# A change to a kernel

A Trainium2 kernel in raw Bass. Each change is traced through the code before it is run; then its result is given, and at the end why.

## The reference

~~~python
import numpy as np
import jax
import jax.numpy as jnp
def _softmax(x, axis=-1):
    return jax.nn.softmax(x, axis=axis)
def _gelu(x):
    return jax.nn.gelu(x, approximate=True)
def _silu(x):
    return jax.nn.silu(x)
def _sigmoid(x):
    return jax.nn.sigmoid(x)
def _layernorm(x, axis=-1, eps=1e-5):
    m = jnp.mean(x, axis=axis, keepdims=True)
    v = jnp.var(x, axis=axis, keepdims=True)
    return (x - m) / jnp.sqrt(v + eps)
def _scatter_add(tgt, idx, src, axis=0):
    return tgt.at[idx].add(src)
def _segment_sum(src, seg, n):
    return jax.ops.segment_sum(src, seg, n)
kernel_name = 'mk_conv_preact_d2_conv_nhwc64_85dc10'
def setup_inputs(seed: int = 0):
    np.random.seed(seed)
    _w = jnp.asarray
    def _rec_inputs():
        import jax
        import jax.numpy as jnp
        _gk = jax.random.key(seed)
        x = -0.000125 + 0.9999 * jax.random.normal(jax.random.fold_in(_gk, 1), (8, 256, 256, 64), jnp.float32)
        return x
    x = _rec_inputs()
    def _L0_conv_setup():
        import jax, jax.numpy as jnp
        import numpy as np
        MODES = 16
        DIMS = 2
        WIDTH = 64
        key = jax.random.key(seed)
        k1, k2, k3, k4 = jax.random.split(key, 4)
        scale = 1.0 / (np.sqrt(2.0) * WIDTH * WIDTH)
        bound = np.sqrt(1.0 / WIDTH)
        x = jax.random.normal(k1, (8, 256, 256, WIDTH), dtype=jnp.float32)
        conv = scale * jax.random.normal(k2, (2, MODES, MODES, WIDTH, WIDTH), dtype=jnp.float32)
        skip_kernel = jax.random.uniform(k3, (WIDTH, WIDTH), minval=-bound, maxval=bound, dtype=jnp.float32)
        skip_bias = jax.random.uniform(k4, (WIDTH,), minval=-bound, maxval=bound, dtype=jnp.float32)
        return {'x': x, 'conv': conv, 'skip_kernel': skip_kernel, 'skip_bias': skip_bias}
    _L0_conv_all = _L0_conv_setup()
    _L0_conv_in = {k: v for k, v in _L0_conv_all.items() if k in ('conv', 'skip_kernel', 'skip_bias', )}
    del _L0_conv_all
    def _L1_conv_setup():
        import jax, jax.numpy as jnp
        import numpy as np
        def _complex_matmul_2d(a, w):
            wr, wi = (w[..., 0], w[..., 1])
            ar, ai = (jnp.real(a), jnp.imag(a))
            out_r = jnp.einsum('bixy,ioxy->boxy', ar, wr) - jnp.einsum('bixy,ioxy->boxy', ai, wi)
            out_i = jnp.einsum('bixy,ioxy->boxy', ai, wr) + jnp.einsum('bixy,ioxy->boxy', ar, wi)
            return out_r + 1j * out_i
        key = jax.random.key(seed)
        ks = jax.random.split(key, 5)
        B, M, N, C, NM = (16, 256, 256, 64, 32)
        x = jax.random.normal(ks[0], (B, M, N, C), dtype=jnp.float32)
        fw_scale = 1.0 / (C * C) ** 0.5 * 0.5
        fw1 = jax.random.normal(ks[1], (C, C, NM, NM, 2), dtype=jnp.float32) * fw_scale
        fw2 = jax.random.normal(ks[2], (C, C, NM, NM, 2), dtype=jnp.float32) * fw_scale
        W = jax.random.normal(ks[3], (C, C), dtype=jnp.float32) * (1.0 / C ** 0.5)
        b = jnp.zeros((C,), dtype=jnp.float32)
        return {'x': x, 'fw1': fw1, 'fw2': fw2, 'W': W, 'b': b}
    _L1_conv_all = _L1_conv_setup()
    _L1_conv_in = {k: v for k, v in _L1_conv_all.items() if k in ('fw1', 'fw2', 'W', 'b', )}
    del _L1_conv_all
    return {
        "x": x,
        "L0_conv_conv": _L0_conv_in["conv"],
        "L0_conv_skip_kernel": _L0_conv_in["skip_kernel"],
        "L0_conv_skip_bias": _L0_conv_in["skip_bias"],
        "L1_conv_fw1": _L1_conv_in["fw1"],
        "L1_conv_fw2": _L1_conv_in["fw2"],
        "L1_conv_W": _L1_conv_in["W"],
        "L1_conv_b": _L1_conv_in["b"],
    }
def reference(x, L0_conv_conv, L0_conv_skip_kernel, L0_conv_skip_bias, L1_conv_fw1, L1_conv_fw2, L1_conv_W, L1_conv_b):
    import jax
    import jax.numpy as jnp
    def _L0_conv_ref(x, conv, skip_kernel, skip_bias):
        import jax, jax.numpy as jnp
        import numpy as np
        MODES = 16
        DIMS = 2
        WIDTH = 64
        spatial = x.shape[-DIMS - 1:-1]
        w = conv[0] + 1j * conv[1]
        x_ft = jnp.fft.rfftn(x, axes=(-3, -2))
        x_ft_trunc = x_ft[..., :MODES, :MODES, :]
        out_trunc = jnp.einsum('bxyi,xyio->bxyo', x_ft_trunc, w)
        out_ft = jnp.zeros(x_ft.shape[:-1] + (WIDTH,), dtype=x_ft.dtype)
        out_ft = out_ft.at[..., :MODES, :MODES, :].set(out_trunc)
        spectral = jnp.fft.irfftn(out_ft, s=spatial, axes=(-3, -2))
        skip = x @ skip_kernel + skip_bias
        return spectral + skip
    def _L1_conv_ref(x, fw1, fw2, W, b):
        import jax, jax.numpy as jnp
        import numpy as np
        def _complex_matmul_2d(a, w):
            wr, wi = (w[..., 0], w[..., 1])
            ar, ai = (jnp.real(a), jnp.imag(a))
            out_r = jnp.einsum('bixy,ioxy->boxy', ar, wr) - jnp.einsum('bixy,ioxy->boxy', ai, wi)
            out_i = jnp.einsum('bixy,ioxy->boxy', ai, wr) + jnp.einsum('bixy,ioxy->boxy', ar, wi)
            return out_r + 1j * out_i
        B, M, N, C = x.shape
        nm = fw1.shape[2]
        O = fw1.shape[1]
        xt = jnp.transpose(x, (0, 3, 1, 2))
        scale_fwd = jnp.sqrt(jnp.asarray(M * N, dtype=jnp.float32))
        x_ft = jnp.fft.rfft2(xt, s=(M, N)) / scale_fwd
        a = x_ft[:, :, :nm, :nm]
        blk1 = _complex_matmul_2d(a, fw1)
        blk2 = _complex_matmul_2d(a, fw2)
        out_ft = jnp.zeros((B, O, N, M // 2 + 1), dtype=x_ft.dtype)
        out_ft = out_ft.at[:, :, :nm, :nm].set(blk1)
        out_ft = out_ft.at[:, :, N - nm:, :nm].set(blk2)
        out = jnp.fft.irfft2(out_ft, s=(N, M))
        scale_bwd = jnp.sqrt(jnp.asarray(N * (M // 2 + 1), dtype=jnp.float32))
        out = out / scale_bwd
        out = jnp.transpose(out, (0, 2, 3, 1))
        res = out @ W + b
        return jax.nn.relu(res + out)
    def _gn(v, G=32, eps=1e-5):
        B_, H_, W_, C_ = v.shape
        g = v.reshape(B_, H_, W_, G, C_ // G)
        m = jnp.mean(g, axis=(1, 2, 4), keepdims=True)
        s = jnp.var(g, axis=(1, 2, 4), keepdims=True)
        return ((g - m) / jnp.sqrt(s + eps)).reshape(v.shape)
    def _ln_c(v, eps=1e-6):
        m = jnp.mean(v, axis=-1, keepdims=True)
        s = jnp.var(v, axis=-1, keepdims=True)
        return (v - m) / jnp.sqrt(s + eps)
    def _ln_t(v, eps=1e-5):
        m = jnp.mean(v, axis=-1, keepdims=True)
        s = jnp.var(v, axis=-1, keepdims=True)
        return (v - m) / jnp.sqrt(s + eps)
    def _to_tokens(v):
        B_, H_, W_, C_ = v.shape
        return v.reshape(B_, H_ * W_, C_)
    def _from_tokens(t, like):
        return t.reshape(like.shape)
    x = x + _L0_conv_ref(_gn(x), L0_conv_conv, L0_conv_skip_kernel, L0_conv_skip_bias)
    x = x + _L1_conv_ref(_gn(x), L1_conv_fw1, L1_conv_fw2, L1_conv_W, L1_conv_b)
    return x
_drawn_inputs = setup_inputs
def setup_inputs(seed=0):
    import zlib
    import numpy as np
    out = dict(_drawn_inputs(seed))
    spreads = {'L1_conv_b': (0.0, 0.1)}
    factors = {'L0_conv_conv': 200.0, 'L1_conv_fw1': 200.0, 'L1_conv_fw2': 200.0, 'L1_conv_W': 200.0}
    for name, (base, spread) in spreads.items():
        noise = np.random.default_rng([zlib.crc32(name.encode()), seed]).standard_normal(out[name].shape)
        drawn = base * np.exp(spread * noise) if base else spread * noise
        out[name] = jnp.asarray(drawn.astype(out[name].dtype))
    for name, factor in factors.items():
        out[name] = (out[name] * factor).astype(out[name].dtype)
    return out
~~~

## The kernel

This version passes the check below. Parts that the changes do not touch are left out, as marked.

~~~python
from contextlib import ExitStack
import numpy as np
import concourse.bass as bass
from concourse import mybir
F32 = mybir.dt.float32
F16 = mybir.dt.float16
ALU = mybir.AluOpType
ACT = mybir.ActivationFunctionType
AX = mybir.AxisListType
N = 256
C = 64
P = 128
HALVES = N // P
K0 = 16
K1 = 32
EPS = 1e-5
CW = 16
# ... lines 18 to 20 left out
KC = 4
OH = C // 2
class Memory:
    def __init__(self, nc):
        self.nc, self.stack = nc, ExitStack()
    def sb(self, name, shape, dt=F32):
        return self.stack.enter_context(self.nc.sbuf_tensor(name, shape, dt))
    def ps(self, name, shape, dt=F32):
        return self.stack.enter_context(self.nc.psum_tensor(name, shape, dt))
    def sem(self, name):
        return self.stack.enter_context(self.nc.semaphore(name))
# ... lines 32 to 35 left out
def load_constants(nc, pairs):
    with Memory(nc) as m:
        landed = m.sem("constants_landed")
        with nc.Block() as block:
            @block.sync
            def _(sp):
                for dst, src in pairs:
                    sp.dma_start(dst, src).then_inc(landed, 16)
                sp.wait_ge(landed, 16 * len(pairs))
def pass_1(nc, B, x, modes_x, gram, rows_dft, cols_dft, eye):
    with Memory(nc) as m:
        stage = [[m.sb(f"stage{s}_{i}", [P, CW, C]) for i in range(QUADS)] for s in range(2)]
        parts = [m.sb(f"parts{s}", [P, QUADS, CW, 2 * C], F16) for s in range(2)]
        rows = [m.sb(f"rows{i}", [P, C, P]) for i in range(2)]
# ... lines 50 to 55 left out
        landed = [[m.sem(f"stage_landed{s}_{i}") for i in range(QUADS)] for s in range(2)]
# ... lines 57 to 67 left out
        block = m.stack.enter_context(nc.Block())
        STEPS = P // CW
# ... lines 70 to 80 left out
        def _(sp):
            with sp.Fori(0, B) as b:
                for t in range(STEPS):
                    for i in range(QUADS):
                        hh, blk = divmod(i, 2)
                        sp.wait_ge(low, (b * STEPS + t) * QUADS + i + 1)
                        sp.dma_start(
                            stage[t % 2][i][:, :, :],
                            x[bass.ds(b, 1), hh * P:(hh + 1) * P, blk * P + t * CW:blk * P + (t + 1) * CW, :]
                            .rearrange("o h w c -> h (o w) c")).then_inc(landed[t % 2][i], 16)
# ... lines 91 to 93 left out
        def _(act):
            def split(b, t, i):
                act.wait_ge(landed[t % 2][i], 16 * (b * (STEPS // 2) + t // 2 + 1))
                if i == 0:
                    act.wait_ge(parts_used, b * STEPS + t + 1)
                nc.scalar.activation(parts[t % 2][:, i, :, 0:C], stage[t % 2][i][:, :, :], ACT.Copy).then_inc(high, 1)
            def take_rows(b, parity, t, lag):
                act.wait_ge(rows_ready, 2 * (b * STEPS + t) + 1)
# ... lines 102 to 118 left out
            def store_modes(b, last):
                act.wait_ge(modes_taken, 2 * b + 4)
                for q in range(2):
                    dst = modes_x[b:b + 1] if last else modes_x[bass.ds(b, 1), :, :, :, :]
# ... lines 123 to 154 left out
        def _(dve):
# ... lines 156 to 163 left out
            def split(b, t, i):
                dve.wait_ge(high, (b * STEPS + t) * QUADS + i + 1)
# ... lines 166 to 168 left out
            def take_rows(b, parity, t, lag):
                dve.wait_ge(rows_ready, 2 * (b * STEPS + t) + 2)
# ... lines 171 to 182 left out
            def take_gram(b):
                dve.wait_ge(parts_used, (b + 1) * STEPS + 2)
# ... lines 185 to 218 left out
        def _(pe):
            def row_products(b, t, half):
                pe.wait_ge(rows_taken[half], b * STEPS + t + 1)
                v = parts[t % 2]
                n = 0
                for hh in range(HALVES):
                    if half == 0:
                        pe.wait_ge(low, (b * STEPS + t) * QUADS + 2 * (hh + 1) + 2 * QUADS)
# ... lines 227 to 247 left out
            def turn(b, parity, s):
                if s == 0:
                    for i in range(2):
                        pe.wait_ge(rows_taken[i], (b + 1) * STEPS + 1)
# ... lines 252 to 295 left out
def norm_0(nc, B, gram, apply, modes_x, planes_d, x1_modes, fw, fw_first, w):
# ... lines 297 to 300 left out
    xm = x1_modes
    with Memory(nc) as m:
# ... lines 303 to 319 left out
        planes = [m.sb(f"planes{i}", [B * K0, XB, C]) for i in range(2)]
# ... lines 321 to 327 left out
        ps_plane = [m.ps(f"ps_plane{i}", [P, XB, C]) for i in range(2)]
# ... lines 329 to 351 left out
        plane_ready = m.sem("plane_ready")
        plane_taken = m.sem("plane_taken")
        plane_split = m.sem("norm_plane_split")
        planes_stored = m.sem("layer_0_planes_stored")
        zeroed = m.sem("plane_zeroed")
# ... lines 357 to 363 stand in the diff
        PIECES = 4 * B
        def piece(t):
            b, q = divmod(t, 4)
            return xm[0:C, b, :, :, :].rearrange("c x r y -> c (x r y)")[:, q * 512:(q + 1) * 512]
        def pieces_of(bank):
            return range(bank * PIECES // BANKS, (bank + 1) * PIECES // BANKS)
        def plane_slots(t):
            plane, q = divmod(t, K0 // XB)
            return [plane_parts[:, plane, part, q * XB:(q + 1) * XB, :] for part in range(2)]
        @block.sync
        def _(sp):
            for b in range(B):
                sp.dma_start(xm[0:C, b, :, :, :], modes_x[b]).then_inc(modes_landed, 16)
            for k in range(MODES // MC):
                if k >= 2:
                    sp.wait_ge(mix_ready, (k - 1) * MC // MB)
                for r in range(2):
                    sp.dma_start(
                        weights[k % 2][r * C:(r + 1) * C, :, :],
                        w["conv"][r].rearrange("x y i o -> i (x y) o")[:, k * MC:(k + 1) * MC, :],
                    ).then_inc(weights_landed[k % 2], 16)
            sp.wait_ge(mix_ready, BANKS)
            for f in range(2):
                sp.dma_start(fw_slot(fw_first, f), fw_chunk(fw[f], 0, 0)).then_inc(fw_landed, 16)
            for g in range(2):
                for first, row, plane in ((0, COS_0, g), (1, SIN_0, g + 1)):
                    sp.wait_ge(plane_split, 2 * (plane + 1))
                    for part in range(2):
# ... lines 392 to 401 stand in the diff
        def _(pool):
            nc.gpsimd.memset(zeros[:, :], 0.0).then_inc(zeroed, 1)
            pool.wait_ge(zeroed, 1)
            for d, other in ((slice(0, C), 1), (slice(C, P), 0)):
                nc.gpsimd.memset(apply[d, :, :, :, other], 0.0).then_inc(zeroed, 1)
            pool.wait_ge(zeroed, 3)
            for part in range(2):
                for g in range(2):
                    pool.dma_start(planes_d[:, part, g, K0:K1, COS_0:ROWS, :].rearrange("b y k c -> b y (k c)"),
                                   zeros[:, :]).then_inc(zeros_stored, 16)
            for t in range(6):
                pool.wait_ge(plane_taken, 2 * (t + 1))
                high, low = plane_slots(t)
                nc.gpsimd.tensor_tensor(low, planes[t % 2][:, :, :], high, ALU.subtract).then_inc(plane_split, 1)
            pool.wait_ge(zeros_stored, 16 * 4)
        @block.scalar
        def _(act):
            for b in range(B):
                act.dma_start(xm[C:, b, 0:K0, :, :], modes_x[b, :, 0:K0]).then_inc(modes_landed, 16)
            for n in range(2):
                act.wait_ge(var_ready, n + 1)
                nc.scalar.activation(std[0:P >> n, :], var[0:P >> n, :], ACT.Sqrt).then_inc(std_ready, 1)
                if n == 1:
                    act.wait_ge(centered, 1)
                    for b in range(1, B, 2):
                        v = xm[0:C, b, :, :, :].rearrange("p x r y -> p (x r y)")
                        nc.scalar.activation(v, v, ACT.Copy, scale=rstd[0:C, b:b + 1]).then_inc(x1_ready[1], 1)
# ... lines 429 to 439 left out
                for t in range(6):
# ... lines 441 to 443 left out
                    for dst in (plane_slots(t)[0], planes[t % 2][:, :, :]):
                        nc.scalar.activation(dst, ps_plane[t % 2][0:B * K0, :, :], ACT.Copy).then_inc(plane_taken, 1)
        @block.vector
        def _(dve):
            count = [0]
            def step(ins):
# ... lines 450 to 452 left out
            def norm(n, rows):
# ... lines 454 to 457 left out
                nc.vector.tensor_scalar(var[0:rows, :], var[0:rows, :], 0.0, EPS, ALU.max, ALU.add).then_inc(var_ready, 1)
# ... lines 459 to 464 left out
                nc.vector.scalar_tensor_tensor(out=shift[0:rows, :], in0=means[0:rows, 0, :], scalar=-1.0,
                                               in1=rstd[0:rows, :], op0=ALU.mult, op1=ALU.mult).then_inc(shift_ready, 1)
# ... lines 467 to 469 left out
            for b in range(B):
                ins = nc.vector.tensor_tensor(scratch[:, b, :], products[:, b, :], w["eye_twice"][:, :], ALU.mult)
# ... lines 472 to 475 left out
            nc.vector.tensor_scalar(sums[:, 0, :], xm[:, :, 0, 0, 0], 1 / N, None, ALU.mult).then_inc(sums_ready, 1)
            norm(0, P)
            for b in range(B):
                ins = nc.vector.scalar_tensor_tensor(out=A[:, b, :], in0=w["skip"][:, :], scalar=rstd[:, b:b + 1],
                                                     in1=w["eye_twice"][:, :], op0=ALU.mult, op1=ALU.add)
            ins.then_inc(A_ready, 1)
            for b in range(B):
                for d in range(2):
                    rows = slice(d * C, (d + 1) * C)
                    for r in range(2):
                        src = xm[rows, b, 0:K0, r if d == 0 else 1 - r, 0:K0]
                        dst = mixed_in[rows, :, r, b].rearrange("p (x y) -> p x y", x=K0)
# ... lines 488 to 492 left out
            for d in range(2):
                rows = slice(d * C, (d + 1) * C)
                ins = nc.vector.scalar_tensor_tensor(out=mixed_in[rows, 0, d, :], in0=shift[rows, :], scalar=float(N),
# ... lines 496 to 523 left out
            dve.wait_ge(mix_taken, BANKS)
# ... lines 525 to 533 left out
            for b in range(B):
                for r in range(2):
                    ins = nc.vector.tensor_tensor(xm[0:C, b, 0:K0, r, 0:K0], xm[0:C, b, 0:K0, r, 0:K0],
                                                  S_real[:, r, :, b, :], ALU.add)
            step(ins)
            for b in range(B):
                for r in range(2):
                    ins = nc.vector.scalar_tensor_tensor(out=S_real[:, r, :, b, :], in0=xm[0:C, b, 0:K0, r, 0:K0],
# ... lines 542 to 549 left out
            nc.vector.tensor_scalar(sums[0:C, 0, :], xm[0:C, :, 0, 0, 0], 1 / N, None, ALU.mult).then_inc(sums_ready, 1)
            nc.vector.tensor_scalar(sums[0:C, 1, :], cross_sum[:, :], 1 / N / N, None, ALU.mult).then_inc(sums_ready, 1)
            norm(1, C)
            nc.vector.scalar_tensor_tensor(out=xm[0:C, :, 0, 0, 0], in0=means[0:C, 0, :], scalar=float(-N),
                                           in1=xm[0:C, :, 0, 0, 0], op0=ALU.mult, op1=ALU.add).then_inc(centered, 1)
            dve.wait_ge(centered, 1)
            for b in range(0, B, 2):
                v = xm[0:C, b, :, :, :].rearrange("p x r y -> p (x r y)")
                nc.vector.tensor_scalar(v, v, rstd[0:C, b:b + 1], None, ALU.mult).then_inc(x1_ready[0], 1)
        @block.tensor
        def _(pe):
# ... lines 561 to 624 left out
def mixing_1(nc, B, x1_modes, fw, fw_first, mixed):
    SL = 2
    MG = K1 // 4
    R = 2 * 2 * B
    PASSES = C // OH
    CHUNK_STEPS = PASSES * KC
    BANKS = 4
    TURN = 8
    with Memory(nc) as m:
        weights = [fw_first] + [m.sb(f"fw{i}", [P, OH, KC, 2 * K1]) for i in range(1, SL)]
        blocks = [m.sb(f"blocks{i}", [P, 2, B, 2, K1]) for i in range(KC)]
        out = [m.sb(f"mix_out{i}", [P, MG, KC, 2 * C]) for i in range(2)]
        zeros = m.sb("mix_zeros", [2 * B, K1 // 2 * 2 * C])
        ps = [m.ps(f"mix_ps{i}", [P, MG, 2 * OH]) for i in range(BANKS)]
# ... lines 639 to 645 stand in the diff
        stored_1 = [m.sem(f"mix1_stored_1{i}") for i in range(2)]
        block = m.stack.enter_context(nc.Block())
        CHUNKS_1 = K1 // KC
        LOADS = CHUNKS_1 * PASSES
        def load(eng, f, n):
            chunk, part = divmod(n, PASSES)
            if n >= SL:
                eng.wait_ge(ready, (n - SL + 1) * KC)
            eng.dma_start(fw_slot(weights[n % SL], f), fw_chunk(fw[f], chunk * KC * 2 * K1, part)
                          ).then_inc(landed[n % SL], 16)
        @block.sync
        def _(sp):
            def store(chunk):
                sp.wait_ge(taken, (chunk + 1) * CHUNK_STEPS + BANKS)
                k, q = divmod(chunk * KC, TURN)
                for j in range(4):
                    sp.dma_start(mixed[0, :, :, k, j * MG:(j + 1) * MG, q:q + KC, :].rearrange("b r y q w -> (b r) y (q w)"),
                                 out[chunk % 2][32 * j:32 * j + R // 2, :, :, :].rearrange("p y q w -> p y (q w)"),
                                 ).then_inc(stored_0[chunk % 2], 16)
            sp.sem_inc(landed[0], 32)
            for n in range(1, SL):
                load(sp, 0, n)
            for chunk in range(CHUNKS_1):
                for n in range(chunk * PASSES + SL, (chunk + 1) * PASSES + SL):
                    if n < LOADS:
                        load(sp, 0, n)
                store(chunk)
            for i in range(2):
                sp.wait_ge(stored_0[i], 64 * (CHUNKS_1 // 2) + 1)
        @block.scalar
        def _(act):
            def store(chunk):
                act.wait_ge(taken, (chunk + 1) * CHUNK_STEPS + BANKS)
                for k in range(KC):
                    t, x = divmod(chunk * KC + k, TURN)
                    at, q = K1 // TURN - (x > 0) - t, -x % TURN
                    for j in range(4):
                        act.dma_start(mixed[1, :, :, at, j * MG:(j + 1) * MG, q, :].rearrange("b r y w -> (b r) y w"),
                                      out[chunk % 2][32 * j + R // 2:32 * j + R, :, k, :]).then_inc(stored_1[chunk % 2], 16)
            for n in range(1, SL):
                load(act, 1, n)
            for chunk in range(CHUNKS_1):
                for n in range(chunk * PASSES + SL, (chunk + 1) * PASSES + SL):
                    if n < LOADS:
                        load(act, 1, n)
                store(chunk)
            for i in range(2):
# ... lines 693 to 713 stand in the diff
            with pe.Fori(0, K1 // TURN) as t:
                for i in range(TURN // KC):
                    for part in range(PASSES):
                        n = i * PASSES + part
                        pe.wait_ge(landed[n % SL], 32 * (t * (TURN // KC * PASSES // SL) + n // SL + 1))
# ... lines 719 to 725 stand in the diff
                                    y = MG * j + g
                                    last = nc.tensor.matmul(
                                        ps[step % BANKS][32 * j:32 * j + R, g, :],
                                        blocks[k][:, :, :, :, y].rearrange("p f b r -> p (f b r)"),
                                        weights[n % SL][:, :, k, 2 * y:2 * y + 2],
                                        start=True, stop=True, tile_position=(0, 32 * j))
                            last.then_inc(ready, 1)
        def quadrants():
# ... lines 734 to 755 stand in the diff
ROWS = ROWS_1 + 2 * K0 - 1
S1 = slice(2, P, 4)
C1_AGAIN = slice(3, P, 4)
C0 = slice(0, P, 8)
S0 = slice(1, P - 8, 8)
C1_FIRST = P - 7
def spread(j, n):
    return slice(j, j + 8 * (n - 1) + 1, 8)
PARTS_IN = 8
def relay_part(nc, D, by_channel, n):
    part = slice(n * C // PARTS_IN, (n + 1) * C // PARTS_IN)
    v = by_channel[:, part, :]
    for dst, src in ((v[:, :, S1], D[:, SIN_1:ROWS_1, part]), (v[:, :, C1_AGAIN], D[:, COS_1 + 1:SIN_1, part]),
                     (v[:, :, C0], D[:, COS_0:SIN_0, part]), (v[:, :, S0], D[:, SIN_0:ROWS, part])):
        nc.gpsimd.tensor_copy(dst, src.rearrange("p k c -> p c k"))
    nc.gpsimd.tensor_copy(v[:, :, C1_FIRST], D[:, COS_1, part])
    return nc.gpsimd.tensor_copy(v.rearrange("p c (a e) -> p c a e", e=8)[:, :, :, 4:6],
                          D[:, COS_1 + 1:SIN_1, part].rearrange("p (a e) c -> p c a e", e=2))
PROJECT_SCALE = 1.0 / (N * float(np.sqrt(np.float32(N * (N // 2 + 1)))))
def project_1(nc, B, mixed, planes_d, w, D, by_channel, planes_landed, planes_turned):
    Q = K1 // 4 + 1
# ... lines 777 to 783 stand in the diff
        GH = [m.sb(f"GH{i}", [P, Q, 2, 2, C]) for i in range(2)]
        turned = [m.sb(f"turned{i}", [P, STEP, P]) for i in range(2)]
        out = [m.sb(f"project_out{i}", [P, 2, 2, 2, Q, C], F16) for i in range(2)]
        ps_turn = [m.ps(f"ps_turn{i}", [P, STEP, P]) for i in range(2)]
        ps_out = [m.ps(f"ps_out{i}", [P, STEP, 2, C]) for i in range(4)]
        cleared = m.sem("raw_cleared")
        landed = [m.sem(f"raw_landed{i}") for i in range(2)]
        combined = m.sem("combined")
        summed = m.sem("summed")
        turn_ready = m.sem("turn_ready")
        turn_taken = m.sem("turn_taken")
        out_ready = m.sem("out_ready")
# ... lines 796 to 801 stand in the diff
            return [out[b % 2][:, h, part, :, q:q + STEP, :] for part in range(2)]
        def load(eng, b):
            v = raw[b % 2]
            for f in range(2):
                src = mixed[f, b].rearrange("r x y q w -> (x y) r (q w)")
                eng.dma_start(v[:, f, :, 0:Q - 1, :, :].rearrange("p r k o w -> p r (k o w)"),
# ... lines 808 to 813 stand in the diff
                sp.wait_ge(cleared, b + 1)
# ... lines 815 to 841 stand in the diff
                dve.wait_ge(landed[b % 2], 16 * LOADS * (b // 2 + 1))
                v = raw[b % 2]
                if b >= 1:
                    dve.wait_ge(summed, 2 * b)
                for f in range(2):
# ... lines 847 to 850 left out
            def add_up(b):
                dve.wait_ge(combined, 4 * (b + 1))
                if b >= 2:
                    dve.wait_ge(turn_ready, (b - 1) * STEPS)
# ... lines 855 to 858 left out
            for i in range(2):
                nc.vector.memset(raw[i][:, :, :, Q - 1, :, :].rearrange("p f r o w -> p (f r) (o w)"),
# ... lines 861 to 864 left out
            for b in range(B):
                for s in range(STEPS):
                    n = b * STEPS + s
                    dve.wait_ge(out_high, n + 1)
                    high, low = out_slots(b, s)
                    for g in range(2):
                        last = nc.vector.scalar_tensor_tensor(out=low[:, g], in0=ps_out[n % 4][:, :, g, :],
                                                              scalar=PROJECT_SCALE, in1=high[:, g], op0=ALU.mult,
                                                              op1=ALU.subtract)
                    last.then_inc(out_taken, 1)
# ... lines 875 to 879 left out
        def _(pe):
# ... lines 881 to 892 left out
            for n in range(B * STEPS):
                if n + 1 < B * STEPS:
                    turn(n + 1)
                pe.wait_ge(turn_taken, n + 1)
                if n >= 4:
                    pe.wait_ge(out_taken, n - 3)
                for j in range(STEP):
                    h = (n % STEPS * STEP + j) // Q
                    first = n % STEPS == 0 and j == 0
# ... lines 902 to 907 left out
        @block.scalar
        def _(act):
            def take_turn(n):
                act.wait_ge(turn_ready, n + 1)
                if n >= 2:
                    act.wait_ge(out_ready, n - 1)
                nc.scalar.activation(turned[n % 2][:, :, :], ps_turn[n % 2][:, :, :], ACT.Copy).then_inc(turn_taken, 1)
            take_turn(0)
            for n in range(B * STEPS):
                b, s = divmod(n, STEPS)
                if n + 1 < B * STEPS:
# ... lines 919 to 926 stand in the diff
                    load(act, b + 2)
                act.wait_ge(out_ready, n + 1)
                nc.scalar.activation(out_slots(b, s)[0], ps_out[n % 4][:, :, :, :].rearrange("p j g c -> p g j c"),
                                     ACT.Copy, scale=PROJECT_SCALE).then_inc(out_high, 1)
WB = 128
# ... lines 932 to 947 left out
def pass_2(nc, B, x, y, apply, planes, w, D, by_channel, planes_landed, planes_turned):
    with Memory(nc) as m:
# ... lines 950 to 974 left out
        block = m.stack.enter_context(nc.Block())
# ... lines 976 to 983 left out
        def _(sp):
# ... lines 985 to 990 left out
            def load_planes(b):
                v = planes[bass.ds(b, 1)].rearrange("o q g y k c -> (o q g y) k c")
                sp.wait_ge(planes_turned, PARTS_2 * b)
                sp.dma_start(D[:, :, :], v).then_inc(planes_landed, 16)
            def fill_tiles(b, t):
                sp.wait_ge(col_taken, group_number(b, t, GROUPS_2 - 1) + 3)
                high, low, zero = high_tile[t], low_tile[t], tile_0[t]
                for dst, src in ((low[C1_AGAIN], high[S1]),
# ... lines 999 to 1001 left out
                    sp.dma_start(dst, src).then_inc(tiles_filled, 16)
# ... lines 1003 to 1035 left out
        def _(pool):
            for t in range(BLOCKS):
                nc.gpsimd.memset(tile_0[t][:, :, :, :], 0.0).then_inc(tiles_cleared, 1)
            for b in range(1, B):
                pool.wait_ge(planes_landed, 16 * (b + 1))
                pool.wait_ge(col_ready, group_number(b - 1, BLOCKS - 1, GROUPS_2 - 1) + 1)
                for n in range(PARTS_2):
                    relay_part(nc, D, by_channel, n).then_inc(planes_turned, 1)
        @block.scalar
        def _(act):
# ... lines 1046 to 1076 left out
        def _(dve):
# ... lines 1078 to 1118 left out
        def _(pe):
# ... lines 1120 to 1131 left out
            def columns(b, t, g):
                pe.wait_ge(col_taken, group_number(b, t, g) + 1)
                if t == 0 and g % TURN_GROUPS == 0:
                    pe.wait_ge(planes_turned, PARTS_2 * b + g // TURN_GROUPS + 1)
# ... lines 1136 to 1180 left out
def dft_constants():
# ... lines 1182 to 1200 left out
    rows = parts(np.concatenate([np.cos(a), -np.sin(a[1:])], 0))
# ... lines 1202 to 1224 left out
def prepare(nc, w):
    with Memory(nc) as m:
        done = m.sem("prepared")
        block = m.stack.enter_context(nc.Block())
        @block.vector
        def _(dve):
            project, re, im = w["project"], slice(0, C), slice(C, 2 * C)
            nc.vector.memset(project[:, :, :], 0.0).then_inc(done, 1)
            nc.vector.tensor_scalar(w["bias_n"][:, :], w["bias"][:, :], N / PROJECT_SCALE, None, ALU.mult).then_inc(done, 1)
            dve.wait_ge(done, 2)
            for h, rows, cols in ((0, re, re), (0, im, im), (1, im, re)):
                nc.vector.tensor_tensor(project[rows, h, cols], w["W"][rows, :], w["eye"][rows, rows],
                                        ALU.add).then_inc(done, 1)
            dve.wait_ge(done, 5)
            nc.vector.tensor_scalar(project[re, 1, im], project[re, 0, re], -1.0, None, ALU.mult).then_inc(done, 1)
def two_fourier_layers(nc, x, conv, skip_kernel, skip_bias, fw1, fw2, W, bias, y, tables):
    B = x.shape[0]
# ... lines 1242 to 1245 left out
    with Memory(nc) as m:
# ... lines 1247 to 1268 left out
        with Memory(nc) as mm:
            x1_modes = mm.sb("x1_modes", [P, B, K1, 2, K1])
# ... lines 1271 to 1274 left out
        relayed = (m.sb("planes_in", [P, ROWS, C], F16), m.sb("by_channel", [P, C, P], F16),
                   m.sem("planes_landed"), m.sem("planes_turned"))
# ... lines 1277 to 1294 left out
~~~

## The check

Each version is built for the chip and then run in the instruction-level simulator with its race detector on. The run must end, and the outputs must be finite and agree with the reference within bounds. A version can fail by a data race, a semaphore race, a deadlock, NaN or inf, wrong values, a read of memory that it has not written, or a refusal by the build. The simulator fills memory that was never written with NaN and refuses most reads of bytes that still belong to an earlier tile.

## Change 1, to the kernel above

~~~diff
--- before.py
+++ after.py
@@ -357,7 +357,6 @@
         zeros_stored = m.sem("zeros_stored")
         centered = m.sem("centered")
         x1_ready = [m.sem(f"x1_ready{i}") for i in range(2)]
-        x1_copied = m.sem("x1_copied")
         chain = m.sem("vector_chain")
         block = m.stack.enter_context(nc.Block())
         BANKS = MODES // MB
@@ -392,10 +391,8 @@
                         sp.dma_start(planes_d[:, part, g, 0:K0, row:row + K0 - first, :].rearrange("b y k c -> b y (k c)"),
                                      plane_parts[:, plane, part, first:, :].rearrange("p k c -> p (k c)"),
                                      ).then_inc(planes_stored, 16)
-            for b in range(B):
-                sp.wait_ge(x1_ready[b % 2], b // 2 + 1)
-                sp.dma_start(xm[C:2 * C, b, :, :, :], xm[0:C, b, :, :, :]).then_inc(x1_copied, 16)
-            sp.wait_ge(x1_copied, 16 * B)
+            for i in range(2):
+                sp.wait_ge(x1_ready[i], B // 2)
             sp.wait_ge(planes_stored, 16 * 8)
             sp.wait_ge(fw_landed, 32)
         @block.gpsimd
@@ -639,7 +636,9 @@
         landed = [m.sem(f"fw_landed{i}") for i in range(SL)]
         zeroed = m.sem("zeroed")
         zeros_stored = m.sem("mix_zeros_stored")
-        placed = m.sem("placed")
+        placed_0 = m.sem("placed_0")
+        placed_1 = m.sem("placed_1")
+        zeroed_1 = m.sem("zeroed_1")
         ready = m.sem("mix1_ready")
         taken = m.sem("mix1_taken")
         stored_0 = [m.sem(f"mix1_stored_0{i}") for i in range(2)]
@@ -693,21 +692,22 @@
                 act.wait_ge(stored_1[i], 64 * KC * (CHUNKS_1 // 2) + 1)
         @block.gpsimd
         def _(pool):
+            def place(x):
+                if x >= KC:
+                    pool.wait_ge(ready, x // KC * CHUNK_STEPS - KC + x % KC + 1)
+                nc.gpsimd.tensor_copy(blocks[x % KC][0:C, 0, :, :, :].rearrange("p b r y -> p b (r y)"),
+                                      x1_modes[0:C, :, x, :, :].rearrange("p b r y -> p b (r y)")).then_inc(placed_0, 1)
             for i in range(KC):
-                nc.gpsimd.memset(blocks[i][:, :, :, :, :], 0.0).then_inc(zeroed, 1)
+                nc.gpsimd.memset(blocks[i][0:C, 1, :, :, :], 0.0).then_inc(zeroed, 1)
+                place(i)
             nc.gpsimd.memset(zeros[:, :], 0.0).then_inc(zeroed, 1)
             pool.wait_ge(zeroed, KC + 1)
             for f, x in ((0, K1 // TURN), (1, 0)):
                 for y in (0, K1 // 2):
                     pool.dma_start(mixed[f, :, :, x, y:y + K1 // 2, 0, :].rearrange("b r y w -> (b r) y w"),
                                    zeros[:, :].rearrange("p (y w) -> p y w", w=2 * C)).then_inc(zeros_stored, 16)
-            for x in range(K1):
-                if x >= KC:
-                    pool.wait_ge(ready, x // KC * CHUNK_STEPS - KC + x % KC + 1)
-                for f in range(2):
-                    rows = slice(f * C, (f + 1) * C)
-                    nc.gpsimd.tensor_copy(blocks[x % KC][rows, f, :, :, :].rearrange("p b r y -> p b (r y)"),
-                                          x1_modes[rows, :, x, :, :].rearrange("p b r y -> p b (r y)")).then_inc(placed, 1)
+            for x in range(KC, K1):
+                place(x)
             pool.wait_ge(zeros_stored, 64)
         @block.tensor
         def _(pe):
@@ -719,7 +719,11 @@
                         for k in range(KC):
                             step = n * KC + k
                             if part == 0:
-                                pe.wait_ge(placed, 2 * (t * TURN + i * KC + k + 1))
+                                pe.wait_ge(placed_0, t * TURN + i * KC + k + 1)
+                                pe.wait_ge(placed_1, t * TURN + i * KC + k + 1)
+                                if step < KC:
+                                    pe.wait_ge(zeroed, k + 1)
+                                    pe.wait_ge(zeroed_1, k + 1)
                             pe.wait_ge(taken, t * (TURN * PASSES) + step + 1)
                             for g in range(MG):
                                 for j in range(4):
@@ -734,22 +738,31 @@
             return [slice(32 * j, 32 * j + R) for j in range(4)] if R < 32 else [slice(0, P)]
         @block.vector
         def _(dve):
+            def place(x):
+                nc.vector.tensor_copy(blocks[x % KC][C:, 1, :, :, :].rearrange("p b r y -> p b (r y)"),
+                                      x1_modes[0:C, :, x, :, :].rearrange("p b r y -> p b (r y)")).then_inc(placed_1, 1)
             dve.sem_inc(taken, BANKS)
             for i in range(2):
                 dve.sem_inc(stored_0[i], 1)
                 dve.sem_inc(stored_1[i], 1)
-            with dve.Fori(0, K1 // TURN) as t:
-                for i in range(TURN // KC):
-                    dve.wait_ge(stored_0[i], 64 * t + 1)
-                    dve.wait_ge(stored_1[i], 64 * KC * t + 1)
-                    for part in range(PASSES):
-                        for k in range(KC):
-                            step = (i * PASSES + part) * KC + k
-                            dve.wait_ge(ready, t * (TURN * PASSES) + step + 1)
-                            for rows in quadrants():
-                                last = nc.vector.tensor_copy(out[i][rows, :, k, part * 2 * OH:(part + 1) * 2 * OH],
-                                                             ps[step % BANKS][rows, :, :])
-                            last.then_inc(taken, 1)
+            for i in range(KC):
+                nc.vector.memset(blocks[i][C:, 0, :, :, :], 0.0).then_inc(zeroed_1, 1)
+                place(i)
+            for chunk in range(CHUNKS_1):
+                i = chunk % 2
+                if chunk >= 2:
+                    dve.wait_ge(stored_0[i], 64 * (chunk // 2) + 1)
+                    dve.wait_ge(stored_1[i], 64 * KC * (chunk // 2) + 1)
+                for part in range(PASSES):
+                    for k in range(KC):
+                        step = part * KC + k
+                        dve.wait_ge(ready, chunk * CHUNK_STEPS + step + 1)
+                        for rows in quadrants():
+                            last = nc.vector.tensor_copy(out[i][rows, :, k, part * 2 * OH:(part + 1) * 2 * OH],
+                                                         ps[step % BANKS][rows, :, :])
+                        last.then_inc(taken, 1)
+                        if part == PASSES - 1 and chunk + 1 < CHUNKS_1:
+                            place((chunk + 1) * KC + k)
 COS_1, SIN_1 = 0, K1 + 1
 ROWS_1 = 2 * K1 + 1
 COS_0, SIN_0 = ROWS_1, ROWS_1 + K0
@@ -777,7 +790,8 @@
     STEP = 3
     STEPS = 2 * Q // STEP
     LOADS = 4
-    STORES = 11
+    STORES = 7
+    STORES_LOW = 4
     with Memory(nc) as m:
         raw = [m.sb(f"raw{i}", [P, 2, 2, Q, C, 2]) for i in range(2)]
         T = [m.sb(f"T{f}", [P, Q, 2, C]) for f in range(2)]
@@ -796,6 +810,7 @@
         out_high = m.sem("out_high")
         out_taken = m.sem("out_taken")
         stored = [m.sem(f"planes_stored{i}") for i in range(2)]
+        stored_low = [m.sem(f"planes_stored_low{i}") for i in range(2)]
         block = m.stack.enter_context(nc.Block())
         def out_slots(b, s):
             h, q = divmod(s * STEP, Q)
@@ -808,6 +823,21 @@
                               src[0:P]).then_inc(landed[b % 2], 16)
                 eng.dma_start(v[0:K1, f, :, Q - 1, :, :].rearrange("p r o w -> p r (o w)"),
                               src[P:, :, 0:2 * C]).then_inc(landed[b % 2], 16)
+        def stores(b):
+            v = out[b % 2]
+            dst = planes_d[b].rearrange("q g y k c -> y (q g) (k c)")
+            PX = (Q - 1) * C
+            G, H = (v[:, h, :, :, :, :].rearrange("p q g k c -> p (q g) (k c)") for h in range(2))
+            upper = [
+                (dst[:, :, K1 * C:SIN_1 * C], G[0:K1, :, PX:]),
+                (dst[:, :, SIN_1 * C:SIN_1 * C + PX - C], H[0:K1, :, C:PX]),
+                (dst[:, :, (ROWS_1 - 1) * C:ROWS_1 * C], H[0:K1, :, PX:])]
+            lower = []
+            for g in range(4):
+                upper.append((dst[:, g, 0:4 * PX].rearrange("y (x k) -> x y k", x=4), G[:, g, 0:PX]))
+                lower.append((dst[:, g, SIN_1 * C + PX - C:SIN_1 * C + 4 * PX - C]
+                              .rearrange("y (x k) -> x y k", x=3), H[K1:, g, 0:PX]))
+            return upper, lower
         @block.sync
         def _(sp):
             for b in range(min(B, 2)):
@@ -815,27 +845,23 @@
                 load(sp, b)
             for b in range(B):
                 sp.wait_ge(out_taken, (b + 1) * STEPS)
-                v = out[b % 2]
-                dst = planes_d[b].rearrange("q g y k c -> y (q g) (k c)")
-                PX = (Q - 1) * C
-                G, H = (v[:, h, :, :, :, :].rearrange("p q g k c -> p (q g) (k c)") for h in range(2))
-                stores = [
-                    (dst[:, :, K1 * C:SIN_1 * C], G[0:K1, :, PX:]),
-                    (dst[:, :, SIN_1 * C:SIN_1 * C + PX - C], H[0:K1, :, C:PX]),
-                    (dst[:, :, (ROWS_1 - 1) * C:ROWS_1 * C], H[0:K1, :, PX:])]
-                for g in range(4):
-                    stores.append((dst[:, g, 0:4 * PX].rearrange("y (x k) -> x y k", x=4), G[:, g, 0:PX]))
-                    stores.append((dst[:, g, SIN_1 * C + PX - C:SIN_1 * C + 4 * PX - C]
-                                   .rearrange("y (x k) -> x y k", x=3), H[K1:, g, 0:PX]))
-                for rows, src in stores:
+                for rows, src in stores(b)[0]:
                     sp.dma_start(rows, src).then_inc(stored[b % 2], 16)
             for i in range(min(B, 2)):
                 sp.wait_ge(stored[i], 16 * STORES * ((B - i + 1) // 2))
         @block.gpsimd
         def _(pool):
-            pool.wait_ge(planes_landed, 16)
-            for n in range(PARTS_IN):
-                relay_part(nc, D, by_channel, n).then_inc(planes_turned, 1)
+            for b in range(B):
+                pool.wait_ge(out_taken, (b + 1) * STEPS)
+                for rows, src in stores(b)[1]:
+                    pool.dma_start(rows, src).then_inc(stored_low[b % 2], 16)
+                if b == 2:
+                    pool.wait_ge(planes_landed, 16)
+                if 2 <= b < 2 + PARTS_IN // 2:
+                    for n in range(2 * (b - 2), 2 * (b - 1)):
+                        relay_part(nc, D, by_channel, n).then_inc(planes_turned, 1)
+            for i in range(min(B, 2)):
+                pool.wait_ge(stored_low[i], 16 * STORES_LOW * ((B - i + 1) // 2))
         @block.vector
         def _(dve):
             def combine(b):
@@ -919,8 +945,10 @@
                     take_turn(n + 1)
                 if b >= 2 and s == 0:
                     act.wait_ge(stored[b % 2], 16 * STORES * (b // 2))
+                    act.wait_ge(stored_low[b % 2], 16 * STORES_LOW * (b // 2))
                 if (b, s) == (1, STEPS - 1):
                     act.wait_ge(stored[0], 16 * STORES)
+                    act.wait_ge(stored_low[0], 16 * STORES_LOW)
                     act.dma_start(D[:, :, :], planes_d[0].rearrange("q g y k c -> (q g y) k c")).then_inc(planes_landed, 16)
                 if s == 1 and b + 2 < B:
                     act.wait_ge(combined, 4 * (b + 1))
~~~

### Trace

1. The hunks in order.
 - `norm_0` sems: `x1_copied` goes.
 - `norm_0` sync: the DMAs copying `xm[0:C]` to `xm[C:2*C]` go; `sp` waits `x1_ready[i] >= B // 2`.
 - `mixing_1` sems: `placed` becomes `placed_0`, `placed_1`; `zeroed_1` is new.
 - `mixing_1` gpsimd: it clears only `blocks[i][0:C, 1]` and copies only `blocks[..][0:C, 0]`.
 - `mixing_1` tensor: it waits both placed sems, and both zeroed sems when `step < KC`.
 - `mixing_1` vector: it clears `blocks[i][C:, 0]`, copies `x1_modes[0:C]` into `blocks[..][C:, 1]`, and `dve.Fori` becomes a Python loop over chunks.
 - `project_1` constants: `STORES` 11 to 7, `STORES_LOW = 4`, new `stored_low`.
 - `project_1` helper `stores(b)` returns 7 upper and 4 lower pairs.
 - `project_1` sync issues the upper; gpsimd issues the lower and spreads `relay_part` over batches.
 - `project_1` scalar: two added waits on `stored_low`.

2. Removed copy. With B = 8, the vector loop `range(0, B, 2)` increments `x1_ready[0]` four times and the scalar loop `range(1, B, 2)` increments `x1_ready[1]` four times. `sp` waits 4 on each, so the final value is required and every scaling write has finished before `sp` leaves the block. The removed waits were the partial `x1_ready` ones and `x1_copied`; the latter guarded the copying DMAs, which are gone. Who reads `x1_modes[C:]` afterwards? Both printed `place` functions read `x1_modes[0:C, :, x, :, :]`. Stale rows 64..127 are never consumed in `mixing_1`.

3. Contents of `blocks[k]`, shape [128, 2, 8, 2, 32]. Gpsimd writes rows 0..63: f=1 zero, f=0 data. Vector writes rows 64..127: f=0 zero, f=1 data. These four rectangles cover the tile once and reproduce the old block-diagonal layout, since old rows 64..127 held a copy of rows 0..63. No byte is left unwritten, and no two engines write one byte.

4. Is the shifted vector copy legal? It reads partitions 0..63 and writes 64..127, both starting on a quadrant boundary with 64 rows. It has one SBUF input, so the hang rule for two SBUF inputs in different quadrants does not apply; the Trainium skill's Vector engine page lets an instruction's input and output start quadrants be tracked separately, and a change merely holds it. Dtypes are F32 on both sides, and partitions come from dim 0. Shapes match: [64, 8, 64] each.

5. First use. The PE at t=0, i=0, part=0, k waits `placed_0 >= k+1`, `placed_1 >= k+1`, `zeroed >= k+1`, `zeroed_1 >= k+1`. Gpsimd posts memset 0, place 0, memset 1, place 1 and so on; vector does the same. Each counter has a single producing engine, whose queue is strict FIFO, so the value k+1 names the k-th instruction. The fifth `zeroed` increment (`zeros`) comes after the first four and cannot stand in for one. For later t, `step < KC` repeats the wait on values already reached.

6. Reuse of `blocks`. `CHUNK_STEPS` = 8. Gpsimd place(4) waits `ready >= 8-4+0+1 = 5`, which is step 4, the second-pass matmuls with k=0. Vector places `(chunk+1)*KC + k` after `ready >= chunk*8 + 4 + k + 1`: chunk 0, k=0 waits 5 and places x=4. Middle: chunk 3, k=2 waits 31 and places 18; gpsimd's wait for 18 is 4*8-4+2+1 = 31. Last: chunk 6, k=3 waits 56 and places 31; chunk 7 places nothing. PE's final wait is 3*8+4+3+1 = 32 on both, and both counters reach 32.

7. Could moving copies into the vector loop block it? PE needs `placed_1 >= 5` for chunk 1, which vector posts after evacuating step 4 of chunk 0. That evacuation needs only `ready >= 5`, from PE's earlier work. PE may run four steps ahead on `taken`, initialized to 4, and steps 4 to 7 need no new block. Chunk 2's wait on `stored_0[0]` needs `sp`'s store of chunk 0, gated by `taken >= 12`, which vector reaches at the end of chunk 0. No cycle.

8. Unrolled waits. Chunk 2 waits `stored_0[0] >= 65`: 1 seed plus 4 DMAs of 16. It waits `stored_1[0] >= 257`: 1 plus 16 DMAs of 16. Chunk 7 waits 193 and 769, the counts of three earlier stores on slot 1. A later store on that slot cannot add early, because it needs `taken` from the same chunk. The skipped waits at chunks 0 and 1 asked only for the seed 1. `R` = 32, so `quadrants()` gives one slice, and `step % BANKS` is unchanged because 8 is a multiple of 4. The final waits, 257 and 1025, still equal all increments.

9. The split in `project_1`. Q = 9, PX = 512, STEPS = 6. Upper is 3 + 4 = 7 and lower is 4, matching the constants. Do the two queues write common DRAM elements? In units of C, the upper stores cover 0..32, 32..33, 33..40 and 64..65; the lower ones cover 40..64. They are disjoint. The lower source is 96 partitions of 512 F16 elements, into [3, 32, 512], the same shapes as before. A plain copy on the gpsimd queue is allowed, and the source is SBUF, not PSUM. Whether `planes_d` is F16 stands in left-out lines; the former non-casting HWDGE queue carried these very transfers.

10. Reads of `out`. Gpsimd waits `out_taken >= (b+1)*6`; vector posts it after writing low, having waited `out_high >= n+1`, so both parts are complete. Before overwriting at b=2, s=0, scalar waits `stored[0] >= 112` and `stored_low[0] >= 64`; exactly batch 0's DMAs can supply these, since batch 2's wait for `out_taken >= 18`. At b=7 the thresholds are 336 and 192, three batches each. Vector's low writes follow `out_high`, hence the same waits.

11. The load of `D`. At (1, 5) scalar waits both sems for batch 0 in full, then reads `planes_d[0]`. Gpsimd issues batch 0's lower stores after `out_taken >= 6`, with no earlier wait, so scalar cannot hang. At b=2 gpsimd first issues its stores, then waits `planes_landed >= 16`, already issued at n=11. Relay parts: b=2 gives 0 and 1, b=3 gives 2 and 3, b=4 gives 4 and 5, b=5 gives 6 and 7. All eight are posted in order, and the total of `planes_turned` stays 8.

12. Does relaying delay stores into a deadlock? `relay_part` needs only `D`, so batch 3's stores are late at worst. At the end gpsimd waits `stored_low[i] >= 16*4*4 = 256` for each slot, and `sp` waits 448. All DMA writes are complete before the block ends. The four more semaphores and no new SBUF tiles are small growth.

13. Forecast. No step found an unordered access, missing increment or unwritten byte. The riskiest new access is vector's overwrite of `blocks[k][C:, 1]` while PE may be reading it; `dve.wait_ge(ready, chunk * CHUNK_STEPS + step + 1)` in the second pass closes it. Next comes scalar's load of `planes_d[0]`, closed by `act.wait_ge(stored_low[0], 16 * STORES_LOW)`. The version is expected to pass; the remaining doubt lies in left-out lines.

Verdict before the run: it passes the check (chance of passing: 88 in 100).

### Result

The version passed the check. It also gave the right result on a Trainium2 chip.

## Why change 1 passed

A near version produced NaN or inf:

~~~text
NonfiniteError: planes has 196608 nan elements, 25%
~~~

From that version to this one (the hunks that bear on the fault; 7 others are left out):

~~~diff
--- before.py
+++ after.py
@@ -839,13 +852,13 @@
         @block.gpsimd
         def _(pool):
-            pool.wait_ge(planes_landed, 16)
-            for n in range(PARTS_IN):
-                relay_part(nc, D, by_channel, n).then_inc(planes_turned, 1)
-        @block.gpsimd
-        def _(pool):
             for b in range(B):
                 pool.wait_ge(out_taken, (b + 1) * STEPS)
                 for rows, src in stores(b)[1]:
                     pool.dma_start(rows, src).then_inc(stored_low[b % 2], 16)
+                if b == 2:
+                    pool.wait_ge(planes_landed, 16)
+                if 2 <= b < 2 + PARTS_IN // 2:
+                    for n in range(2 * (b - 2), 2 * (b - 1)):
+                        relay_part(nc, D, by_channel, n).then_inc(planes_turned, 1)
             for i in range(min(B, 2)):
                 pool.wait_ge(stored_low[i], 16 * STORES_LOW * ((B - i + 1) // 2))
@@ -936,4 +949,5 @@
                 if (b, s) == (1, STEPS - 1):
                     act.wait_ge(stored[0], 16 * STORES)
+                    act.wait_ge(stored_low[0], 16 * STORES_LOW)
                     act.dma_start(D[:, :, :], planes_d[0].rearrange("q g y k c -> (q g y) k c")).then_inc(planes_landed, 16)
                 if s == 1 and b + 2 < B:
~~~

In `project_1`, 4 of the 11 stores of a batch now go out on the gpsimd queue, while scalar reads `planes_d[0]` back into `D`. Two things keep that read right. Scalar waits `act.wait_ge(stored_low[0], 16 * STORES_LOW)` before the load. Gpsimd issues batch 0's lower stores, behind only `out_taken >= 6`, before it waits `planes_landed` at `b == 2`.

The near version lacked both. Its gpsimd work opened with `pool.wait_ge(planes_landed, 16)` and the relay, in a body ahead of the stores, and scalar waited only `stored[0]`. Scalar could load `planes_d[0]` before any lower store was issued (likely, taking the two bodies as run in printed order).

The message fits exactly. One batch of `planes_d` is 2·2·32·96·64 = 786432 elements. The lower stores cover rows 40 to 64, 24 of 96, which is 196608 elements, 25%. Those were never-written bytes, which the simulator fills with NaN.

The rule comes from the code and the check. The Trainium skill's DMA page adds that a dependent DMA must wait for the earlier one's completion semaphore. Adding the scalar wait without moving the relay would have closed a cycle: `planes_landed` needs `stored_low[0]`, whose stores sit behind `planes_landed` (not run).

The trace in hindsight. The forecast was right. Step 11 decides it: it names the scalar wait on `stored_low` and the absence of any earlier gpsimd wait, and those are the two places where the near version differs. Step 13 ranks that load second, behind the overwrite of `blocks`, which step 6 closes with correct counts.

Step 12 is false in "four more semaphores": five are added (`placed_0`, `placed_1`, `zeroed_1`, two `stored_low`) and two removed (`placed`, `x1_copied`), a net three. Its "batch 3's stores are late at worst" is too narrow: relay parts also come ahead of the stores of batches 4 to 6 on the gpsimd queue. Nothing rests on either.

Step 9 left the dtype of `planes_d` to left-out lines; its unit ranges recount correctly. The passing run, on the chip too, settles that doubt and the shifted vector copy of step 4.

To carry over. When some of a buffer's stores move to another queue with their own semaphore, check that each reader comes behind waits on both semaphores that count all the stores it reads, and that the new queue issues those stores before any wait which depends on that reader.
